# A change to a kernel

A Trainium2 kernel in raw Bass. Each change is traced through the code before it is run; then its result is given, and at the end why.

## The inputs

From the reference program:

~~~python
kernel_name = 'mk_metaformer_d1_conv_nchw512_r4_e4b340'
~~~

The reference program's inputs, by name, type and shape:

~~~text
x: float32 [16, 128, 32, 32]
L0_conv_Wq: float32 [8, 128, 16]
L0_conv_Wk: float32 [8, 128, 16]
L0_conv_Wv: float32 [8, 128, 16]
L0_conv_Wproj: float32 [128, 128]
L0_conv_bproj: float32 [128]
L0_ffn_w_gating: float32 [128, 16]
L0_ffn_w1: float32 [16, 128, 512]
L0_ffn_w2: float32 [16, 512, 128]
~~~

## The kernel

This version passes the check below. Parts that the changes do not touch are left out, as marked.

~~~python
from contextlib import ExitStack
import concourse.bass as bass
from concourse import mybir
FP32 = mybir.dt.float32
F32R = mybir.dt.float32r
BF16 = mybir.dt.bfloat16
I32 = mybir.dt.int32
ALU = mybir.AluOpType
ACT = mybir.ActivationFunctionType
AX = mybir.AxisListType
P = 128
B, C, T = 16, 128, 1024
# ... lines 13 to 15 left out
TB = T // P
HALF = T // 2
SCALE = 1.0 / float(D) ** 0.5
# ... lines 19 to 41 left out
E = 16
HID = 512
HC = HID // P
CAP = T * 2 * 2 // E
GATE_EPS = 1e-9
REG = B * T + P
ROWW = C + 4
SKIP = 1 << 20
BLOCKS = 2 * B * T // P + E
# ... lines 51 to 63 stand in the diff
def wait(eng, sem, value):
    if isinstance(value, int) and value <= 0:
        return
    eng.wait_ge(sem, value)
# ... lines 68 to 75 left out
def metaformer(nc, x, wq, wk, wv, wproj, bproj, wgate, w1, w2, out):
    ctx = ExitStack()
    with ctx:
        def sb(name, shape, dt=FP32):
            return ctx.enter_context(nc.sbuf_tensor("sb_" + name, shape, dt))
        def sem(name):
            return ctx.enter_context(nc.semaphore(name))
        x_v = x.rearrange("b c h w -> b c (h w)")
        out_v = out.rearrange("b c h w -> b c (h w)")
        sorted_rows = nc.dram_tensor("sorted_rows", (E * REG + P, ROWW), FP32, kind="Internal").ap()
        expert_out = nc.dram_tensor("expert_out", (2 * B * T, C), FP32, kind="Internal").ap()
        w2_dram = nc.dram_tensor("w2_dram", (E, HID, C), FP32, kind="Internal").ap()
        table_dram = nc.dram_tensor("table_dram", (2, 3 * P), I32, kind="Internal").ap()
# ... lines 89 to 95 stand in the diff
        qs, ks = stacks[:, 0], stacks[:, 1]
        w2_all = arena_b[:, :].bitcast(FP32).rearrange("p (e c d) -> p e c d", e=E, c=HC)
        arena_c = sb("arena_c", [P, 4 * T + 2 * T])
        parts = arena_c[:, 0:4 * T].rearrange("p (o l t) -> p o l t", o=2, l=2)
        parts_r = arena_c[:, 0:4 * T].bitcast(F32R).rearrange("p (o l t) -> p o l t", o=2, l=2)
        att = arena_c[:, 4 * T:5 * T]
        o_n = arena_c[:, 5 * T:6 * T].rearrange("p (s n d) -> p s n d", s=2, n=HALF // 32)
# ... lines 103 to 107 left out
        w1_blk = cut(WR * HID).rearrange("p (s h) -> p s h", s=WR)
        w2_blk = cut(WR * HID).rearrange("p (s h) -> p s h", s=WR)
        hid = cut(2 * HID).rearrange("p (s h) -> p s h", s=2)
        x1_all = sb("x1_all", [P, B, T])
        x_in = sb("x_in", [P, T])
        xt = sb("xt", [P, TB, P])
        res = sb("res", [P, T])
# ... lines 115 to 117 left out
        rows_i = rows[:, :, :, :].rearrange("p k j w -> p (k j w)").bitcast(I32).rearrange(
# ... lines 119 to 125 left out
        blk_y = arena_d[:, XR * ROWW:XR * ROWW + WR * P].rearrange("p (s d) -> p s d", s=WR)
        blk_xt = arena_d[:, XR * ROWW + WR * P:XR * ROWW + (WR + 2) * P].rearrange("p (s d) -> p s d", s=2)
        blk_dest = arena_d[:, XR * ROWW + (WR + 2) * P:XR * ROWW + (WR + 2) * P + WR].bitcast(I32)
# ... lines 129 to 148 left out
        before = counts[:, 0:TB * 3 * E].rearrange("p (j m e) -> p j m e", j=TB, m=3)
        totals = counts[:, TB * 3 * E:].rearrange("p (m e) -> p m e", m=3)
        small = sb("small", [P, 12, TB])
        kept_n = sb("kept_n", [P, E])
# ... lines 153 to 164 stand in the diff
        ident_b = sb("ident_b", [P, P], BF16)
        ones_b = sb("ones_b", [P, P], BF16)
        tri_b = sb("tri_b", [P, P], BF16)
        mean_m = tok[:, 0, :]
        neg_half = sb("neg_half", [P, TB])
        e_rev = sb("e_rev", [P, TB, E])
        reg_base = sb("reg_base", [P, E])
        part_no = sb("part_no", [P, 1])
        blk_no = sb("blk_no", [P, 3])
        ones_e = sb("ones_e", [P, E])
        iota_i = tok[:, 1:3, :].rearrange("p j c -> p (j c)").bitcast(I32)
# ... lines 176 to 182 left out
        banks = ctx.enter_context(nc.psum_tensor("banks", [P, 8, HALF], FP32))
        ps_score, ps_max = banks[:, 0:RING], banks[:, RING:2 * RING]
        ps_pv, misc = banks[:, 6], banks[:, 7]
        def misc_of(b):
            return banks[:, 4] if b == B - 1 else misc
# ... lines 188 to 204 stand in the diff
        setup_v = sem("setup_v")
        weights_in = sem("weights_in")
        wg_mean = sem("wg_mean")
        x_loaded = sem("x_loaded")
# ... lines 209 to 217 left out
        stacked = [[sem(f"stacked{g}_{l}") for l in range(LAYERS)] for g in range(G)]
# ... lines 219 to 250 left out
        route_b = sem("route_b")
        routed_parts = sem("routed_parts")
        dest_next = sem("dest_next")
        early_counted = sem("early_counted")
# ... lines 255 to 268 left out
        hid_psum = sem("hid_psum")
        hid_done = sem("hid_done")
        y_psum = sem("y_psum")
        dest_copied = sem("dest_copied")
# ... lines 273 to 279 stand in the diff
        out_stored = [sem(f"out_stored{s}") for s in range(2)]
        gp_passed = sem("gp_passed")
        sp_passed = sem("sp_passed")
        dve_passed = sem("dve_passed")
# ... lines 284 to 290 left out
        def _(sp):
# ... lines 292 to 326 left out
            sp.dma_start(bias[:, :], bproj.rearrange("(a c) -> a c", a=1).to_broadcast([P, C])).then_inc(weights_in, 16)
# ... lines 328 to 365 left out
            def load_w1(q):
                es = slice(QUARTER * q, QUARTER * (q + 1))
                sp.wait_ge(pv_done, 32 * (B - 1) + 29 + q)
                sp.dma_start(w1_all[:, es, :], w1_rows[:, es, :]).then_inc(w1_loaded, 16)
            sp.wait_ge(w2_copied_out, 16)
# ... lines 371 to 387 stand in the diff
            load_w1(3)
            sp.wait_ge(setup, SETUP)
            sp.dma_start(sorted_rows[E * REG:E * REG + P, :], pad_row[:, :]).then_inc(pads_written, 16)
            pad_regs = [sp.alloc_register(f"pad{e}") for e in range(E // 2)]
            def pad_half(half):
                sp.reg_load(pad_regs, pad_place[0:1, half * E // 2:(half + 1) * E // 2])
                for reg in pad_regs:
                    row = sp.snap(reg, min_val=0, max_val=E * REG)
                    sp.dma_start(sorted_rows[bass.ds(row, P), :], pad_row[:, :]).then_inc(pads_written, 16)
            sp.wait_ge(tab_in, 16)
            sp.wait_ge(scattered, 256 * EARLY)
            def load_block(r, s, table):
                i = XR * r + s
                row = sp.value_load(table[0:1, 1, i:i + 1] if isinstance(i, int) else table[0:1, 1, bass.ds(i, 1)],
                                    min_val=0, max_val=E * REG)
                wait_apart(sp, sp_passed, y_scaled, i - XR + 1)
# ... lines 404 to 428 stand in the diff
            with sp.Fori(LOAD_ROUND, EARLY_ROUND) as r:
                for s in range(XR):
                    load_block(r, s, tables[1])
            for r in range(EARLY_ROUND, ROUNDS):
# ... lines 433 to 460 stand in the diff
            def step(inst):
                nonlocal n
                n += 1
                inst.then_inc(setup, 1)
            def eye(view, pattern, cm, base_, op, fill):
                gp.wait_ge(setup, n)
                step(nc.gpsimd.affine_select(out=view, in_=view, compare_op=op, fill=fill, base=base_,
# ... lines 468 to 481 left out
            gp.wait_ge(setup, n)
            step(nc.gpsimd.memset(pad_row[:, C:C + 1].bitcast(I32), SKIP))
            at_i = 0
            gp.wait_ge(setup, n)
            for pattern, start, cm, num in (
                ([[0, TB], [-1, E]], E, 0, TB * E), ([[REG, E]], 0, 0, E),
                ([[P, TB], [B * T, 2]], 0, 1, TB * 2), ([[0, 1]], 0, 1, 1), ([[1, 3]], 0, 3, 3),
            ):
                step(nc.gpsimd.iota(iota_i[:, at_i:at_i + num], pattern=pattern, base=start, channel_multiplier=cm))
                at_i += num
            assert n == SETUP, n
            gp.wait_ge(setup, n)
            nc.gpsimd.memset(stacks_f[SIDE + 32:2 * SIDE, 0, :, :, :], 0.0).then_inc(key_rows, 1)
            nc.gpsimd.memset(stacks_f[SIDE + 32:2 * SIDE, 1, :, :, :], 1.0).then_inc(key_rows, 1)
            gp.wait_ge(key_rows, KEY_ROWS)
            def ln_factors(b, which, eps, stats_done, done):
                wait_apart(gp, gp_passed, stats_done, 16 * (b + 1))
                nc.gpsimd.tensor_scalar(ln_var[:, which, :], mean_var[:, which, :, 1], 1.0, eps,
                                        ALU.mult, ALU.add).then_inc(done, 1)
                nc.gpsimd.tensor_scalar(neg_mean[:, which, :], mean_var[:, which, :, 0], -1.0, 0.0,
                                        ALU.mult, ALU.add).then_inc(done, 1)
                wait_apart(gp, gp_passed, done, 3 * b + 2)
                nc.gpsimd.tensor_tensor(out=rstd[:, which, :], in0=ln_var[:, which, :], in1=neg_half[:, :],
                                        op=ALU.pow).then_inc(done, 1)
                wait_apart(gp, gp_passed, done, 3 * b + 3)
            def normalise_x(b):
                ln_factors(b, 0, LN1_EPS, ln1_stats, ln1_scale)
                for j in range(TB):
                    nc.gpsimd.tensor_scalar(xt[:, j, :], xt[:, j, :], neg_mean[:, 0, j:j + 1], rstd[:, 0, j:j + 1],
                                            ALU.add, ALU.mult).then_inc(xt_normed, 1)
            def split_qk(b, i):
                o, half = i // 2, i % 2
                cols = slice(half * HALF, (half + 1) * HALF)
                wait_apart(gp, gp_passed, qk_copied, 4 * b + i + 1)
                nc.gpsimd.tensor_scalar(parts_r[:, o, 0, cols], parts[:, o, 1, cols], 1.0, 0.0, ALU.mult,
                                        ALU.add).then_inc(qk_parts, 1)
                wait_apart(gp, gp_passed, qk_parts, 8 * b + 2 * i + 1)
                nc.gpsimd.tensor_tensor(out=parts_r[:, o, 1, cols], in0=parts[:, o, 1, cols],
                                        in1=parts[:, o, 0, cols], op=ALU.subtract).then_inc(qk_parts, 1)
            def place_v(b, g):
                wait_apart(gp, gp_passed, v_copied, 2 * (b + 1))
                wait_apart(gp, gp_passed, pv_done, 32 * b - 32 + 16 * (g + 1))
                nc.gpsimd.tensor_scalar(v_pad[:, :, HG * g:HG * g + HG, 0:D], v_st[:, :, HG * g:HG * g + HG, :],
                                        1.0, 0.0, ALU.mult, ALU.add).then_inc(v_placed, 1)
            def add_bias(b):
                wait_apart(gp, gp_passed, res_loaded, 16 * (b + 1))
                r3 = res[:, :].rearrange("p (j c) -> p j c", j=TB)
                nc.gpsimd.tensor_tensor(out=r3, in0=r3, in1=bias[:, :].unsqueeze(1).to_broadcast([P, TB, C]),
                                        op=ALU.add).then_inc(res_ready, 1)
            def normalise_tokens(b):
                ln_factors(b, 1, LN2_EPS, ln2_stats, ln2_scale)
                wait_apart(gp, gp_passed, scattered, 256 * b)
                for j in range(TB):
                    yield
                    nc.gpsimd.tensor_scalar(rows[:, 0, j, 0:C], tok[:, j, :], neg_mean[:, 1, j:j + 1],
                                            rstd[:, 1, j:j + 1], ALU.add, ALU.mult).then_inc(rows_normed, 1)
            def fold(out, tile, op, step, after):
                n, src = E // 2, tile
                while n:
                    dst = folds[:, :, 0:n] if n > 1 else out.unsqueeze(2)
# ... lines 542 to 547 left out
            def place_rows(b):
                count = [0]
                def step(inst):
                    inst.then_inc(route_b, 1)
                    count[0] += 1
                def after():
                    wait_apart(gp, gp_passed, route_b, ROUTE_B * b + count[0])
                def over(t):
                    return t.unsqueeze(1).to_broadcast([P, TB, E])
                m1, m2, m2s = (masks[:, :, i, :] for i in range(3))
                wait_apart(gp, gp_passed, cs_taken, b + 1)
                wait_apart(gp, gp_passed, route_a, ROUTE_A * (b + 1))
                step(nc.gpsimd.tensor_tensor(out=tmp[:, :, :], in0=before[:, :, 0, :], in1=m1, op=ALU.mult))
                yield
                after()
                yield from fold(small[:, 8, :], tmp, ALU.add, step, after)
                yield
                after()
                step(nc.gpsimd.tensor_scalar(kept_n[:, :], totals[:, 0, :], float(CAP), None, ALU.min))
                yield
                after()
                step(nc.gpsimd.tensor_tensor(out=tmp2[:, :, :], in0=before[:, :, 1, :], in1=over(kept_n[:, :]),
                                             op=ALU.add))
                yield
                after()
                step(nc.gpsimd.tensor_tensor(out=tmp2[:, :, :], in0=tmp2[:, :, :], in1=m2, op=ALU.mult))
                yield
                after()
                yield from fold(small[:, 9, :], tmp2, ALU.add, step, after)
                yield
                after()
                wait_apart(gp, gp_passed, scattered, 256 * b)
                for k in range(2):
                    step(nc.gpsimd.tensor_scalar(small[:, 8 + k, :], small[:, 8 + k, :], float(CAP), None, ALU.is_lt))
                    yield
                    after()
                    step(nc.gpsimd.tensor_tensor(out=small[:, 10 + k, :], in0=small[:, 3 + k, :], in1=small[:, 7, :],
                                                 op=ALU.mult))
                    yield
                    after()
                    nc.gpsimd.tensor_tensor(out=rows[:, k, :, C + 1], in0=small[:, 10 + k, :],
                                            in1=small[:, 8 + k, :], op=ALU.mult).then_inc(routed_parts, 1)
                    nc.gpsimd.tensor_copy(rows_i[:, k, :, C], dest_f[:, :, k]).then_inc(routed_parts, 1)
                step(nc.gpsimd.tensor_tensor(out=base2[:, :], in0=base[:, :], in1=totals[:, 0, :], op=ALU.add))
                yield
                after()
                for k, mask, start in ((0, m1, base), (1, m2s, base2)):
                    step(nc.gpsimd.tensor_tensor(out=tmp[:, :, :], in0=before[:, :, 2 * k, :], in1=over(start[:, :]),
                                                 op=ALU.add))
                    yield
                    after()
                    step(nc.gpsimd.tensor_tensor(out=tmp[:, :, :], in0=tmp[:, :, :], in1=mask, op=ALU.mult))
                    yield
                    after()
                    yield from fold(small[:, 8 + k, :], tmp, ALU.add, step, after)
                    yield
                    after()
                step(nc.gpsimd.tensor_tensor(out=base[:, :], in0=base2[:, :], in1=totals[:, 2, :], op=ALU.add))
                yield
                after()
                wait_apart(gp, gp_passed, routed_parts, 4 * (b + 1))
                nc.gpsimd.tensor_scalar(dest_f[:, :, :], dest_f[:, :, :], float(T), None,
                                        ALU.add).then_inc(dest_next, 1)
# ... lines 611 to 619 stand in the diff
                    wait(gp, routed, b + 1)
                    wait(gp, rows_copied, 2 * (b + 1))
                if unit is not None:
                    wait(gp, scores_ready, unit)
                nc.gpsimd.indirect_dma_start(
                    out=sorted_rows[:, :], out_offset=bass.IndirectOffsetOnAxis(ap=place[:, k, j:j + 1], axis=0),
                    in_=rows[:, k, j, :], in_offset=None).then_inc(scattered, 16)
            gp.wait_ge(weights_in, WEIGHTS)
            normalise_x(0)
            place_v(0, 0)
            def batch(b, first, last):
# ... lines 631 to 641 left out
                if not first:
                    for _ in normalise_tokens(b - 1):
# ... lines 644 to 646 left out
                        split_qk(b + 1, i)
                    place_v(b + 1, 0)
                add_bias(b)
                if not first:
# ... lines 651 to 657 stand in the diff
                batch(b, b == 0, b == B - 1)
            def scatter_y(r, s):
                wait_apart(gp, gp_passed, y_scaled, XR * r + s + 1)
                wait_apart(gp, gp_passed, dest_copied, XR * r + s + 1)
                nc.gpsimd.indirect_dma_start(
                    out=expert_out[:, :], out_offset=bass.IndirectOffsetOnAxis(ap=blk_dest[:, s % WR:s % WR + 1], axis=0),
                    in_=blk_y[:, s % WR, :], in_offset=None, bounds_check=2 * B * T - 1,
                    oob_is_err=False).then_inc(y_stored[s % WR], 16)
# ... lines 666 to 675 left out
            with gp.Fori(15, BLOCKS // XR) as r:
# ... lines 677 to 679 left out
        def _(act):
# ... lines 681 to 781 left out
            def scale_y(r, s):
                i = XR * r + s
                wait(act, y_stored[s % WR], 16 * (XR // WR * r + s // WR))
                wait(act, y_psum, i + 1)
                nc.scalar.activation(blk_y[:, s % WR, :], ps_o[s % WR], ACT.Copy,
# ... lines 787 to 802 left out
            with act.Fori(7, ROUNDS - 1) as r:
# ... lines 804 to 807 left out
            for s in range(XR):
                if s < XR - 1:
                    copy_block(ROUNDS - 1, s + 1)
                block_relu(ROUNDS - 1, s)
                scale_y(ROUNDS - 1, s - 1)
            scale_y(ROUNDS - 1, XR - 1)
        @block.vector
        def _(dve):
            def take_max(b, m):
# ... lines 817 to 820 left out
                nc.vector.tensor_reduce(out=m_red[:, s % 2, at:at + 1], in_=ps_max[:, m % SLOTS % RING, :], axis=AX.X,
                                        op=ALU.max).then_inc(max_taken, 1)
            def row_maxima(b, s):
# ... lines 824 to 826 left out
                nc.vector.tensor_reduce(out=m_neg[:, s % 2, :],
                                        in_=m_red[:, s % 2, :].rearrange("p (n s) -> p n s", s=2),
                                        axis=AX.X, op=ALU.max, negate=True).then_inc(m_ready, 1)
            def split_m(b, s, step):
# ... lines 831 to 837 left out
                if step == 1:
                    nc.vector.tensor_tensor(out=m_parts[:, :, :, 1, :], in0=neg, in1=m_parts_f[:, :, :, 0, :],
                                            op=ALU.subtract).then_inc(m_split, 1)
            def divide(b, s, step):
# ... lines 842 to 849 left out
                if step == 2:
                    nc.vector.tensor_tensor(out=o_n[:, half, :, D * g:D * (g + 1)], in0=o_t[:, :, 0:D],
                                            in1=o_rec[:, :].unsqueeze(2).to_broadcast([P, HALF // 32, D]),
                                            op=ALU.mult).then_inc(norm_steps, 1)
# ... lines 854 to 865 left out
            def add_residual(b, half):
                cols = slice(half * HALF, (half + 1) * HALF)
                wait(dve, pj_psum, 2 * b + half + 1)
                wait(dve, res_ready, b + 1)
                nc.vector.tensor_tensor(out=x1[:, cols], in0=misc_of(b)[:, :], in1=res[:, cols],
                                        op=ALU.add).then_inc(x1_ready, 1)
            def wide(t, n=E):
                return t.unsqueeze(2).to_broadcast([P, TB, n])
            def choose(b):
# ... lines 875 to 878 left out
                def after():
                    wait(dve, route_a, ROUTE_A * b + count[0])
# ... lines 881 to 883 left out
                nc.vector.tensor_tensor(out=gat[:, :, :], in0=misc_of(b)[:, 0:TB * E].rearrange("p (j e) -> p j e", j=TB),
                                        in1=wide(rstd[:, 1, :]), op=ALU.mult).then_inc(lg_taken, 1)
                wait(dve, lg_taken, b + 1)
                step(nc.vector.tensor_reduce(out=small[:, 0, :], in_=gat[:, :, :], axis=AX.X, op=ALU.max))
                after()
                nc.vector.tensor_tensor(out=gat[:, :, :], in0=gat[:, :, :], in1=wide(small[:, 0, :]),
                                        op=ALU.subtract).then_inc(gate_shifted, 1)
            def choose_experts(b):
# ... lines 892 to 895 left out
                def after():
                    wait(dve, route_a, ROUTE_A * b + count[0])
                m1, m2, m2s = (masks[:, :, i, :] for i in range(3))
                wait(dve, gate_exp, b + 1)
                step(nc.vector.tensor_reduce(out=small[:, 1, :], in_=tmp[:, :, :], axis=AX.X, op=ALU.add))
# ... lines 901 to 905 left out
                step(nc.vector.tensor_tensor(out=gat[:, :, :], in0=tmp[:, :, :], in1=wide(small[:, 2, :]), op=ALU.mult))
                yield
                after()
                for i, mask in ((0, m1), (1, m2)):
                    step(nc.vector.tensor_reduce(out=small[:, 3 + i, :], in_=gat[:, :, :], axis=AX.X, op=ALU.max))
# ... lines 911 to 916 left out
                    step(nc.vector.tensor_tensor(out=tmp[:, :, :], in0=tmp[:, :, :], in1=e_rev[:, :, :], op=ALU.mult))
                    yield
                    after()
                    step(nc.vector.tensor_reduce(out=small[:, 5, :], in_=tmp[:, :, :], axis=AX.X, op=ALU.max))
# ... lines 921 to 926 left out
                    if i == 0:
                        step(nc.vector.tensor_scalar(tmp[:, :, :], mask, -1.0, 1.0, ALU.mult, ALU.add))
                        yield
                        after()
                        step(nc.vector.tensor_tensor(out=gat[:, :, :], in0=gat[:, :, :], in1=tmp[:, :, :],
                                                     op=ALU.mult))
# ... lines 933 to 937 left out
                step(nc.vector.tensor_tensor(out=small[:, 6, :], in0=m1[:, :, 0], in1=m2[:, :, 0], op=ALU.mult))
                yield
                after()
                step(nc.vector.tensor_tensor(out=m2s[:, :, 0], in0=m2[:, :, 0], in1=small[:, 6, :], op=ALU.subtract))
                yield
                after()
                step(nc.vector.tensor_tensor(out=m2s[:, :, 1], in0=m2[:, :, 1], in1=small[:, 6, :], op=ALU.add))
# ... lines 945 to 948 left out
                step(nc.vector.tensor_tensor(out=small[:, 7, :], in0=small[:, 3, :], in1=small[:, 4, :], op=ALU.add))
                yield
                after()
                step(nc.vector.tensor_scalar(small[:, 7, :], small[:, 7, :], GATE_EPS, None, ALU.add))
                yield
                after()
                step(nc.vector.reciprocal(small[:, 7, :], small[:, 7, :]))
                yield
# ... lines 957 to 991 stand in the diff
                yield
                after()
                tab(nc.vector.tensor_single_scalar(blk_n[:, :], blk_n[:, :], 7, op=ALU.logical_shift_right))
                yield
                after()
                tab(nc.vector.memset(begins, 0.0))
                yield
                after()
# ... lines 1000 to 1009 stand in the diff
                yield
                after()
                tab(nc.vector.tensor_tensor_scan(out=ends, data0=ones_3, data1=number, initial=0.0,
# ... lines 1013 to 1035 stand in the diff
                yield
                after()
# ... lines 1038 to 1044 stand in the diff
                    tab(nc.vector.tensor_tensor(out=e_of, in0=e_of, in1=before_of, op=ALU.add))
                    yield
                    after()
                tab(nc.vector.tensor_scalar(before_of, e_of, float(REG), None, ALU.mult))
                yield
                after()
                tab(nc.vector.tensor_tensor(out=row_of, in0=row_of, in1=before_of, op=ALU.add))
                yield
                after()
                tab(nc.vector.tensor_scalar(row_of, row_of, 0.0, None, ALU.max))
# ... lines 1055 to 1057 left out
                tab(nc.vector.tensor_scalar(blk_i[:, 1, :], row_of, float(E * REG), None, ALU.min))
                tab(nc.vector.tensor_scalar(blk_i[:, 0, :], e_of, float(E - 1), None, ALU.min))
                assert tabs[0] == TAB_STEPS * (i + 1), tabs
# ... lines 1061 to 1067 left out
            for dst, num in ((e_rev[:, :, :].rearrange("p j e -> p (j e)"), TB * E), (reg_base[:, :], E),
                             (dest_f[:, :, :].rearrange("p j k -> p (j k)"), TB * 2), (part_no[:, :], 1),
                             (blk_no[:, :], 3)):
                nc.vector.tensor_copy(dst, iota_i[:, at_i:at_i + num]).then_inc(setup_v, 1)
                at_i += num
            nc.vector.tensor_copy(base[:, :], iota_i[:, TB * E:TB * E + E]).then_inc(setup_v, 1)
# ... lines 1074 to 1081 left out
            nc.vector.tensor_tensor(out=wg_c[:, :], in0=misc[:, 0:E], in1=wg_sb[:, :],
                                    op=ALU.subtract).then_inc(setup_v, 1)
            dve.wait_ge(setup_v, 11)
            nc.vector.tensor_scalar(wg_c[:, :], wg_c[:, :], -1.0, None, ALU.mult).then_inc(setup_v, 1)
            for i in range(4):
                o, half = i // 2, i % 2
                cols = slice(half * HALF, (half + 1) * HALF)
                dve.wait_ge(qk_copied, i + 1)
                nc.vector.tensor_copy(parts_r[:, o, 0, cols], parts[:, o, 1, cols]).then_inc(qk_parts, 1)
                dve.wait_ge(qk_parts, 2 * i + 1)
                nc.vector.tensor_tensor(out=parts_r[:, o, 1, cols], in0=parts[:, o, 1, cols], in1=parts[:, o, 0, cols],
                                        op=ALU.subtract).then_inc(qk_parts, 1)
# ... lines 1094 to 1099 left out
            def batch(b, first, last):
                for u in range(SLOTS):
# ... lines 1102 to 1115 left out
                    if not first:
# ... lines 1117 to 1124 left out
                        if u == 38:
                            choose(b - 1)
                        if u == 44:
                            choice = choose_experts(b - 1)
# ... lines 1129 to 1135 stand in the diff
                batch(b, False, False)
            batch(B - 1, False, True)
            for step in range(4):
                divide(B, -1, step)
# ... lines 1140 to 1149 left out
            def copy_weights(i, s, e):
                wait(dve, hid_psum, i - WR + 1)
                nc.vector.tensor_copy(w1_blk[:, s % WR, :], w1_all[:, bass.ds(e, 1), :].rearrange(
                    "p a h -> p (a h)")).then_inc(w1_copied, 1)
                wait(dve, y_psum, i - WR + 1)
                nc.vector.tensor_copy(w2_blk[:, s % WR, :], w2_all[:, bass.ds(e, 1), :, :].rearrange(
                    "p a c d -> p (a c d)")).then_inc(w2_copied, 1)
            def copy_dest(r, s):
                wait(dve, y_stored[s % WR], 16 * (XR // WR * r + s // WR))
# ... lines 1159 to 1172 stand in the diff
                nc.vector.tensor_tensor(out=o_of(b)[:, cols], in0=ps_y(b, half), in1=x1_all[:, b, cols],
                                        op=ALU.add).then_inc(out_ready, 1)
            def blocks(r, count, table, images=None, piece=None):
                experts = experts_of(XR * r + WLEAD, table)
                for s in range(XR):
                    if s < count:
                        copy_weights(XR * r + s + WLEAD, s + WLEAD, experts[s])
                    copy_dest(r, s)
                    if piece is not None:
                        piece(XR * r + s)
                    if images is not None:
                        if s == 0:
                            sum_y(images)
                        if s == 3:
                            add_x1(images, 0)
                            sum_y(images + 1)
                        if s == 4:
                            add_x1(images, 1)
                        if s == 6:
                            add_x1(images + 1, 0)
# ... lines 1193 to 1199 stand in the diff
                if i == 14:
                    norm_means(B - 1, 1, ln2_stats)
                if i == 20:
# ... lines 1203 to 1213 stand in the diff
                copy_weights(s, s, experts[s])
            for r in range(15):
                blocks(r, XR, tables[0], None, last_image)
            with dve.Fori(15, TABLE_ROUND) as r:
                blocks(r, XR, tables[0])
            dve.wait_ge(tab_in, 32)
            with dve.Fori(TABLE_ROUND, EARLY_ROUND) as r:
                blocks(r, XR, tables[1])
# ... lines 1222 to 1230 stand in the diff
                    add_x1(b, half)
        @block.tensor
        def _(pe):
            freed = [None]
# ... lines 1235 to 1404 left out
            def hidden(r, s):
# ... lines 1406 to 1409 left out
                for c in range(HC):
                    last = nc.tensor.matmul(ps_h[:, s % 2, c * P:(c + 1) * P], w1_blk[:, s % WR, c * P:(c + 1) * P],
                                            blk_xt[:, s % 2, :], start=True, stop=True)
                last.then_inc(hid_psum, 1)
            def outputs(i, s):
                wait(pe, hid_done, i + 1)
                wait(pe, w2_copied, i + 1)
                wait(pe, y_scaled, i - WR + 1)
                for c in range(HC):
                    last = nc.tensor.matmul(ps_o[s % WR], hid[:, s % 2, c * P:(c + 1) * P],
                                            w2_blk[:, s % WR, c * P:(c + 1) * P], start=(c == 0), stop=(c == HC - 1))
# ... lines 1421 to 1423 left out
                    transpose_block(r, s + 1)
                hidden(r, s)
                if not first:
                    outputs(XR * r + s - 1, s - 1)
# ... lines 1428 to 1435 stand in the diff
                        last = nc.tensor.transpose(ps_y(b, half)[:, j * P:(j + 1) * P],
                                                   y_of(b, 0)[:, TB // 2 * half + j, :], ident[:, :])
                    last.then_inc(yt_psum, 1)
            pe.wait_ge(m_copied, STAGES * B)
# ... lines 1440 to 1448 left out
            with pe.Fori(7, EARLY_ROUND) as r:
                for s in range(XR):
                    block_steps(r, s, False, False)
            for r in range(EARLY_ROUND, ROUNDS):
# ... lines 1453 to 1464 stand in the diff
_OUTS = [((16, 128, 32, 32), 'float32')]
def kernel(**inputs):
    import numpy as _np
    import concourse.bacc as _bacc
# ... lines 1469 to 1483 left out
~~~

## The check

Each version is built for the chip and then run in the instruction-level simulator with its race detector on. The run must end, and the outputs must be finite and agree with the reference within bounds. A version can fail by a data race, a semaphore race, a deadlock, NaN or inf, wrong values, a read of memory that it has not written, or a refusal by the build. The simulator fills memory that was never written with NaN and refuses most reads of bytes that still belong to an earlier tile.

## Change 1, to the kernel above

~~~diff
--- before.py
+++ after.py
@@ -51,13 +51,15 @@
 XR = 8
 WR = 4
 WLEAD = 3
-TAB_STEPS = 29
+TAB_STEPS = 32
 EARLY = 12
 EARLY_BLOCKS = EARLY * 2 * T // P + E
 EARLY_ROUND = EARLY_BLOCKS // XR + 1
+MIDDLE = 14
+MIDDLE_BLOCKS = MIDDLE * 2 * T // P + E
 ROUNDS = BLOCKS // XR
 FULL_BLOCKS = (EARLY * 2 * T - E * (P - 1)) // P
-LOAD_ROUND, TABLE_ROUND = 18, 19
+LOAD_ROUND, TABLE_ROUND = 19, 20
 assert XR * LOAD_ROUND <= FULL_BLOCKS and XR * TABLE_ROUND + WLEAD <= FULL_BLOCKS
 QUARTER = E // 4
 ROUTE_A, ROUTE_B = 23, 30
@@ -89,7 +91,7 @@
         arena_a = sb("arena_a", [P, PRING * HALF])
         probs = arena_a[:, :].rearrange("p (u t) -> p u t", u=PRING)
         w1_all = arena_a[:, :].rearrange("p (e h) -> p e h", e=E)
-        late_y = arena_a[:, :].rearrange("p (s k j d) -> p s k j d", s=B - EARLY, k=2, j=TB)
+        late_y = arena_a[:, 0:(B - MIDDLE) * 2 * T].rearrange("p (s k j d) -> p s k j d", s=B - MIDDLE, k=2, j=TB)
         arena_b = sb("arena_b", [P, 2 * G * LAYERS * T], F32R)
         stacks = arena_b[:, :].rearrange("p (o g l t) -> p o g l t", o=2, g=G, l=LAYERS)
         stacks_f = arena_b[:, :].bitcast(FP32).rearrange("p (o g l t) -> p o g l t", o=2, g=G, l=LAYERS)
@@ -153,12 +155,13 @@
         base2 = sb("base2", [P, E])
         base = sb("base", [P, E])
         early_base = sb("early_base", [P, E])
+        middle_base = sb("middle_base", [P, E])
         dest_f = sb("dest_f", [P, TB, 2])
         place = sb("place", [P, 2, TB], I32)
         pad_row = sb("pad_row", [P, ROWW])
         pad_place = sb("pad_place", [P, E], I32)
-        blk_f = sb("blk_f", [P, 13 * E + 18 * E + 9])
-        blk_n = sb("blk_n", [P, 3 * E], I32)
+        blk_f = sb("blk_f", [P, 17 * E + 12 * E + 9])
+        blk_n = sb("blk_n", [P, 4 * E], I32)
         blk_i = sb("blk_i", [P, 2, 3], I32)
         tables = [t.bitcast(I32).rearrange("o (n b) -> o n b", n=2) for t in (m_row[0:1, 0:4 * P], x_in[0:1, 0:6 * P])]
         ident = sb("ident", [P, P])
@@ -188,17 +191,17 @@
         ps_h, ps_xt = banks[:, 0:2], banks[:, 6:8]
         ps_o = [banks[:, 2 + s % 2, s // 2 * P:(s // 2 + 1) * P] for s in range(WR)]
         def y_of(b, k):
-            if b >= EARLY:
-                return late_y[:, b - EARLY, k]
+            if b >= MIDDLE:
+                return late_y[:, b - MIDDLE, k]
             if b % 2 == 0:
                 return (tok, xt)[k][:, :, :]
             return v_rows if k == 0 else flat_rows[:, 0:T].rearrange("p (j d) -> p j d", j=TB)
         def o_of(b):
-            if b >= EARLY:
+            if b >= MIDDLE:
                 return x1_all[:, b, :]
             return res[:, :] if b % 2 == 0 else flat_rows[:, T:2 * T]
         def ps_y(b, half):
-            return banks[:, 2 * (b % 2) + half, :] if b >= EARLY else banks[:, 4 + half, :]
+            return banks[:, 2 * (b % 2) + half, :] if b >= MIDDLE else banks[:, 4 + half, :]
         setup = sem("setup")
         key_rows = sem("key_rows")
         w2_copied_out = sem("w2_copied_out")
@@ -273,7 +276,7 @@
         y_scaled = sem("y_scaled")
         y_stored = [sem(f"y_stored{s}") for s in range(WR)]
         y_loaded = [sem(f"y_loaded{s}") for s in range(2)]
-        late_loaded = [sem(f"late_loaded{s}") for s in range(B - EARLY)]
+        late_loaded = [sem(f"late_loaded{s}") for s in range(B - MIDDLE)]
         y_summed = sem("y_summed")
         yt_psum = sem("yt_psum")
         out_ready = sem("out_ready")
@@ -371,17 +374,20 @@
             sp.wait_ge(scores_ready, SLOTS * (B - 1) + SLOTS // 2)
             load_w2(0)
             load_w2(2)
-            def load_table(i, cols):
+            def store_table(i):
                 sp.wait_ge(tab_steps, TAB_STEPS * (i + 1))
                 for n in range(2):
                     sp.dma_start(table_dram[n].rearrange("(p c) -> p c", p=P), blk_i[:, n, :]).then_inc(tab_out, 16)
+            def load_table(i, cols):
                 sp.wait_ge(tab_out, 32 * (i + 1))
                 sp.dma_start(tables[i][:, :, 0:cols], table_dram[:, 0:cols].rearrange("(o n) b -> o n b", o=1)).then_inc(
                     tab_in, 16)
             sp.wait_ge(m_loaded, 16 * SIDES * STAGES * B)
+            store_table(0)
+            load_w1(0)
             load_table(0, 2 * P)
-            for q in range(3):
-                load_w1(q)
+            load_w1(1)
+            load_w1(2)
             sp.wait_ge(scores_ready, SLOTS * B)
             load_w2(1)
             load_w2(3)
@@ -404,25 +410,34 @@
                 wait_apart(sp, sp_passed, dest_copied, i - XR + 1)
                 sp.dma_start(blk_in[:, s, :], sorted_rows[bass.ds(row, P), :]).then_inc(blk_loaded[s], 16)
             def load_y(b):
-                if b < EARLY:
+                if b < MIDDLE:
                     wait(sp, yt_psum, 2 * (b - 1))
                 for k in range(2):
                     sp.dma_start(y_of(b, k), expert_out[k * B * T + b * T:k * B * T + (b + 1) * T, :].rearrange(
                         "(j p) d -> p j d", p=P)).then_inc(
-                            y_loaded[b % 2] if b < EARLY else late_loaded[b - EARLY], 16)
+                            y_loaded[b % 2] if b < MIDDLE else late_loaded[b - MIDDLE], 16)
             def store_out(b):
                 wait(sp, out_ready, 2 * (b + 1))
                 sp.dma_start(out_v[b], o_of(b)).then_inc(out_stored[b % 2], 16)
             for s in range(XR):
                 load_block(0, s, tables[0])
             store_x1(B - 1)
-            with sp.Fori(1, LOAD_ROUND) as r:
+            with sp.Fori(1, 15) as r:
                 for s in range(XR):
                     load_block(r, s, tables[0])
             sp.wait_ge(pads_ready, 1)
-            for half in range(2):
-                pad_half(half)
+            pad_half(0)
+            for s in range(XR):
+                load_block(15, s, tables[0])
+            pad_half(1)
+            for s in range(XR):
+                load_block(16, s, tables[0])
+            store_table(1)
+            for s in range(XR):
+                load_block(17, s, tables[0])
             load_table(1, 3 * P)
+            for s in range(XR):
+                load_block(18, s, tables[0])
             sp.wait_ge(tab_in, 32)
             sp.wait_ge(scattered, 256 * B)
             sp.wait_ge(pads_written, 16 * (E + 1))
@@ -433,28 +448,30 @@
                 b = 2 * (r - EARLY_ROUND)
                 for s in range(XR):
                     load_block(r, s, tables[1])
-                    if s == 4 and b < EARLY:
+                    if s == 4 and b < MIDDLE:
                         for t in range(WR):
-                            sp.wait_ge(y_stored[t], 16 * EARLY_BLOCKS // WR)
+                            sp.wait_ge(y_stored[t], 16 * (EARLY_BLOCKS if b < EARLY else MIDDLE_BLOCKS) // WR)
                         load_y(b)
-                    if s == 5 and 0 < b <= EARLY:
+                    if s == 5 and 0 < b < MIDDLE:
                         store_out(b - 2)
-                    if s == 7 and b < EARLY:
+                    if s == 7 and b < MIDDLE:
                         load_y(b + 1)
                     if s == 1 and b >= 4:
                         store_out(b - 3)
-            store_out(EARLY - 1)
+            store_out(MIDDLE - 3)
             for s in range(WR):
                 sp.wait_ge(y_stored[s], 16 * (BLOCKS // WR))
-            for b in range(EARLY, B):
+            for b in range(MIDDLE, B):
                 load_y(b)
-            for b in range(EARLY, B):
+            store_out(MIDDLE - 2)
+            store_out(MIDDLE - 1)
+            for b in range(MIDDLE, B):
                 for half in range(2):
                     cols = slice(half * HALF, (half + 1) * HALF)
                     sp.wait_ge(out_ready, 2 * b + half + 1)
                     sp.dma_start(out_v[b, :, cols], o_of(b)[:, cols]).then_inc(out_stored[b % 2], 16)
             for s in range(2):
-                sp.wait_ge(out_stored[s], 16 * (B // 2) + 16 * (B - EARLY) // 2)
+                sp.wait_ge(out_stored[s], 16 * (B // 2) + 16 * (B - MIDDLE) // 2)
         @block.gpsimd
         def _(gp):
             n = 0
@@ -611,9 +628,9 @@
                 nc.gpsimd.tensor_copy(place[:, :, :], small[:, 8:10, :]).then_inc(routed, 1)
                 wait_apart(gp, gp_passed, dest_next, b + 1)
                 assert count[0] == ROUTE_B, count
-            def keep_counts():
-                wait(gp, route_b, ROUTE_B * EARLY)
-                nc.gpsimd.tensor_copy(early_base[:, :], base[:, :]).then_inc(early_counted, 1)
+            def keep_counts(images, kept):
+                wait(gp, route_b, ROUTE_B * images)
+                nc.gpsimd.tensor_copy(kept[:, :], base[:, :]).then_inc(early_counted, 1)
             def scatter(b, n, unit=None):
                 k, j = n // TB, n % TB
                 if n == 0:
@@ -651,7 +668,9 @@
                     for _ in place_rows(b - 1):
                         pass
                     if b == EARLY:
-                        keep_counts()
+                        keep_counts(EARLY, early_base)
+                    if b == MIDDLE:
+                        keep_counts(MIDDLE, middle_base)
                     for n in range(16 if last else 8):
                         scatter(b - 1, n, at + 96 + (2 if last else 4) * n)
             for b in range(B):
@@ -957,35 +976,35 @@
                 after()
                 assert count[0] == ROUTE_A, count
             tabs = [0]
-            def list_blocks(i, all_base):
+            def list_blocks(i, mid_base, all_base):
                 def tab(inst):
                     tabs[0] += 1
                     inst.then_inc(tab_steps, 1)
                 def after():
                     dve.wait_ge(tab_steps, tabs[0])
-                counted = blk_f[:, 0:3 * E].rearrange("p (n e) -> p n e", n=3)
-                kinds = blk_f[:, 0:3 * E]
-                begins = blk_f[:, 3 * E:7 * E]
-                number, ends = blk_f[:, 7 * E:10 * E], blk_f[:, 10 * E:13 * E]
-                le = blk_f[:, 13 * E:22 * E].rearrange("p (c e) -> p c e", c=3)
-                lb = blk_f[:, 22 * E:31 * E].rearrange("p (c e) -> p c e", c=3)
-                e_of, before_of, row_of = (blk_f[:, 31 * E + 3 * k:31 * E + 3 * k + 3] for k in range(3))
-                ones_3 = blk_f[:, 13 * E:16 * E]
+                counted = blk_f[:, 0:4 * E].rearrange("p (n e) -> p n e", n=4)
+                kinds = blk_f[:, 0:4 * E]
+                begins = blk_f[:, 4 * E:9 * E]
+                number, ends = blk_f[:, 9 * E:13 * E], blk_f[:, 13 * E:17 * E]
+                le = blk_f[:, 17 * E:29 * E].rearrange("p (c e) -> p c e", c=3)
+                e_of, before_of, row_of = (blk_f[:, 29 * E + 3 * k:29 * E + 3 * k + 3] for k in range(3))
+                ones_3 = blk_f[:, 17 * E:21 * E]
                 def three(t):
-                    return t.unsqueeze(1).to_broadcast([P, 3, 3 * E])
-                dve.wait_ge(early_counted, 1)
+                    return t.unsqueeze(1).to_broadcast([P, 3, 4 * E])
+                dve.wait_ge(early_counted, 2)
                 tab(nc.vector.tensor_tensor(out=counted[:, 0, :], in0=early_base[:, :], in1=reg_base[:, :],
                                             op=ALU.subtract))
                 yield
                 after()
-                tab(nc.vector.tensor_tensor(out=counted[:, 2, :], in0=all_base[:, :], in1=reg_base[:, :],
-                                            op=ALU.subtract))
-                yield
-                after()
+                for k, kept in ((2, mid_base), (3, all_base)):
+                    tab(nc.vector.tensor_tensor(out=counted[:, k, :], in0=kept[:, :], in1=reg_base[:, :],
+                                                op=ALU.subtract))
+                    yield
+                    after()
                 tab(nc.vector.tensor_scalar(counted[:, 1, :], counted[:, 0, :], float(P - 1), None, ALU.add))
                 yield
                 after()
-                tab(nc.vector.tensor_scalar(counted[:, 2, :], counted[:, 2, :], float(P - 1), None, ALU.add))
+                tab(nc.vector.tensor_scalar(counted[:, 2:4, :], counted[:, 2:4, :], float(P - 1), None, ALU.add))
                 yield
                 after()
                 tab(nc.vector.tensor_scalar(blk_n[:, :], kinds, 0.0, None, ALU.add))
@@ -1000,10 +1019,10 @@
                 tab(nc.vector.tensor_copy(kinds, blk_n[:, :]))
                 yield
                 after()
-                tab(nc.vector.tensor_copy(begins[:, E:3 * E], kinds[:, 0:2 * E]))
-                yield
-                after()
-                tab(nc.vector.tensor_tensor(out=number, in0=kinds, in1=begins[:, 0:3 * E], op=ALU.subtract))
+                tab(nc.vector.tensor_copy(begins[:, E:4 * E], kinds[:, 0:3 * E]))
+                yield
+                after()
+                tab(nc.vector.tensor_tensor(out=number, in0=kinds, in1=begins[:, 0:4 * E], op=ALU.subtract))
                 yield
                 after()
                 tab(nc.vector.memset(ones_3, 1.0))
@@ -1013,23 +1032,23 @@
                                                  op0=ALU.mult, op1=ALU.add))
                 yield
                 after()
-                tab(nc.vector.tensor_tensor(out=number, in0=number, in1=begins[:, 0:3 * E], op=ALU.add))
-                yield
-                after()
-                tab(nc.vector.tensor_tensor(out=number, in0=number, in1=begins[:, 1:3 * E + 1], op=ALU.subtract))
+                tab(nc.vector.tensor_tensor(out=number, in0=number, in1=begins[:, 0:4 * E], op=ALU.add))
+                yield
+                after()
+                tab(nc.vector.tensor_tensor(out=number, in0=number, in1=begins[:, 1:4 * E + 1], op=ALU.subtract))
                 yield
                 after()
                 tab(nc.vector.tensor_tensor(out=le, in0=three(ends),
-                                            in1=blk_no[:, :].unsqueeze(2).to_broadcast([P, 3, 3 * E]), op=ALU.is_le))
+                                            in1=blk_no[:, :].unsqueeze(2).to_broadcast([P, 3, 4 * E]), op=ALU.is_le))
                 yield
                 after()
                 tab(nc.vector.tensor_reduce(out=e_of, in_=le, axis=AX.X, op=ALU.add))
                 yield
                 after()
-                tab(nc.vector.tensor_tensor(out=lb, in0=le, in1=three(number), op=ALU.mult))
-                yield
-                after()
-                tab(nc.vector.tensor_reduce(out=before_of, in_=lb, axis=AX.X, op=ALU.add))
+                tab(nc.vector.tensor_tensor(out=le, in0=le, in1=three(number), op=ALU.mult))
+                yield
+                after()
+                tab(nc.vector.tensor_reduce(out=before_of, in_=le, axis=AX.X, op=ALU.add))
                 yield
                 after()
                 tab(nc.vector.tensor_tensor(out=row_of, in0=blk_no[:, :], in1=before_of, op=ALU.subtract))
@@ -1038,7 +1057,7 @@
                 tab(nc.vector.tensor_scalar(row_of, row_of, float(P), None, ALU.mult))
                 yield
                 after()
-                for _ in range(2):
+                for _ in range(3):
                     tab(nc.vector.tensor_scalar(before_of, e_of, float(E), -float(E), ALU.is_ge, ALU.mult))
                     yield
                     after()
@@ -1129,7 +1148,7 @@
                         if u >= 44 and u % UNITS not in BUSY:
                             next(choice, None)
                     if last and u == 88:
-                        for _ in list_blocks(0, early_base):
+                        for _ in list_blocks(0, early_base, early_base):
                             pass
             batch(0, True, False)
             for b in range(1, B - 1):
@@ -1159,14 +1178,14 @@
                 wait(dve, blk_loaded[s], 16 * (r + 1))
                 nc.vector.tensor_copy(blk_dest[:, s % WR:s % WR + 1], blk_in[:, s, C:C + 1].bitcast(I32)).then_inc(dest_copied, 1)
             def sum_y(b):
-                if b < EARLY:
+                if b < MIDDLE:
                     wait(dve, y_loaded[b % 2], 32 * (b // 2 + 1))
                 else:
-                    dve.wait_ge(late_loaded[b - EARLY], 32)
+                    dve.wait_ge(late_loaded[b - MIDDLE], 32)
                 nc.vector.tensor_tensor(out=y_of(b, 0), in0=y_of(b, 0), in1=y_of(b, 1),
                                         op=ALU.add).then_inc(y_summed, 1)
             def add_x1(b, half):
-                if b < EARLY:
+                if b < MIDDLE:
                     wait(dve, out_stored[b % 2], 16 * (b // 2))
                 wait(dve, yt_psum, 2 * b + half + 1)
                 cols = slice(half * HALF, (half + 1) * HALF)
@@ -1193,7 +1212,7 @@
                         if s == 7:
                             add_x1(images + 1, 1)
             choice = choose_experts(B - 1)
-            listed = list_blocks(1, base)
+            listed = list_blocks(1, middle_base, base)
             def last_image(i):
                 if 6 <= i < 14:
                     norm_stats(B - 1, 1, tok_copied, ln2_stats, i - 6)
@@ -1203,11 +1222,11 @@
                     choose(B - 1)
                 if 24 <= i < 48:
                     next(choice, None)
-                if i == 89:
+                if i == 87:
                     dve.wait_ge(routed, B)
                     nc.vector.tensor_scalar(pad_place[:, :], base[:, :], part_no[:, 0:1], None,
                                             ALU.add).then_inc(pads_ready, 1)
-                if 91 <= i < 91 + TAB_STEPS:
+                if 88 <= i < 88 + TAB_STEPS:
                     next(listed, None)
             experts = experts_of(0, tables[0])
             for s in range(WLEAD):
@@ -1222,9 +1241,9 @@
             dve.wait_ge(x1_stored, 16 * B)
             for r in range(EARLY_ROUND, ROUNDS):
                 b = 2 * (r - EARLY_ROUND)
-                blocks(r, XR if r < ROUNDS - 1 else XR - WLEAD, tables[1], b if b < EARLY else None)
-            sum_y(EARLY)
-            for b in range(EARLY, B):
+                blocks(r, XR if r < ROUNDS - 1 else XR - WLEAD, tables[1], b if b < MIDDLE else None)
+            sum_y(MIDDLE)
+            for b in range(MIDDLE, B):
                 if b + 1 < B:
                     sum_y(b + 1)
                 for half in range(2):
@@ -1428,8 +1447,8 @@
             def transpose_y(b):
                 wait(pe, y_summed, b + 1)
                 for half in range(2):
-                    if b >= EARLY:
-                        wait(pe, out_ready, 2 * b - 4 + half + 1 if b > EARLY + 1 else 2 * EARLY)
+                    if b >= MIDDLE:
+                        wait(pe, out_ready, 2 * b - 4 + half + 1 if b > MIDDLE + 1 else 2 * MIDDLE)
                     else:
                         wait(pe, out_ready, 2 * b - 2 + half + 1)
                     for j in range(TB // 2):
@@ -1453,12 +1472,12 @@
                 b = 2 * (r - EARLY_ROUND)
                 for s in range(XR):
                     block_steps(r, s, False, r == ROUNDS - 1 and s == XR - 1)
-                    if s in (3, 6) and b < EARLY:
+                    if s in (3, 6) and b < MIDDLE:
                         transpose_y(b + s // 4)
             outputs(BLOCKS - 1, XR - 1)
             pe.wait_ge(hid_done, BLOCKS)
             pe.wait_ge(y_scaled, BLOCKS)
-            for b in range(EARLY, B):
+            for b in range(MIDDLE, B):
                 transpose_y(b)
 _INS = ['x', 'L0_conv_Wq', 'L0_conv_Wk', 'L0_conv_Wv', 'L0_conv_Wproj', 'L0_conv_bproj', 'L0_ffn_w_gating',
         'L0_ffn_w1', 'L0_ffn_w2']
~~~

### Trace

1. The hunks, in order.
 - Constants: TAB_STEPS 29→32, new MIDDLE=14 and MIDDLE_BLOCKS, LOAD_ROUND/TABLE_ROUND 19/20.
 - `late_y` now covers two images in arena_a.
 - SBUF: `middle_base` added, `blk_f` resized, `blk_n` widened to 4E.
 - `y_of`, `o_of`, `ps_y` and `late_loaded` switch from EARLY to MIDDLE.
 - SP: `load_table` is split into `store_table` and `load_table`, and `load_w1(0)` moves between them. Rounds 15..18 are unrolled around the pads and table 1. The tail loads and stores are renumbered.
 - GPSIMD: `keep_counts` is called twice.
 - DVE: `list_blocks` gets four kinds, the piece indices become 87 and 88, and the tail moves to MIDDLE.
 - PE: `transpose_y` bounds move to MIDDLE.

2. Constants. BLOCKS = 272, ROUNDS = 34, EARLY_BLOCKS = 208, EARLY_ROUND = 27, MIDDLE_BLOCKS = 240. FULL_BLOCKS = (24576−2032)//128 = 176. The assert needs 8·19 = 152 ≤ 176 and 160+3 = 163 ≤ 176, and both hold. SBUF per partition: `middle_base` +64 B, `blk_n` +64 B, `blk_f` 31E+9→29E+9 = −128 B. The net is zero.

3. Does the step count match 32? The tabs are: counted0 (1), kept loop (2,3), +127 twice (4,5), blk_n (6), shift (7), begins (8), kinds (9), copy (10), number (11), ones (12), scan (13), two number steps (14,15), le (16), e_of (17), mult (18), before (19), row_of (20,21), three loop trips (22–27), ×REG (28), add (29), max (30), two blk_i (31,32). That gives 32. The `next` calls run at i = 88..119 and `last_image` reaches i = 15·8−1 = 119. The last two tabs share a segment, so 31 calls emit everything by i = 118.

4. Buffers in `list_blocks`. counted is 0:4E, begins 4E:9E, number 9E:13E, ends 13E:17E, le 17E:29E (3×4E), scalars 29E:29E+9. `ones_3` overlays le, but the scan reads it before le is written, with a tab wait between. `begins[:, 1:4E+1]` reads element 4E, which the memset zeroes and the copy to E:4E leaves alone. The in-place `le` multiply is elementwise. Every operand was written beforehand.

5. Does the arithmetic name the right rows? The sum over finished segments of number+begins−next begins telescopes to ends − begins of the current segment, so row_of is the block's place within its expert. e_of lies in 0..64, and three subtractions of 16 bring 63 to 15 and 64 to 16. For 64 the row is at least 16·REG and is clamped to E·REG, the pad region; the expert is clamped to 15. Table 0 passes early_base for both later bases, so kinds 2 and 3 have zero length, and kinds 0 and 1 match table 1. Switching tables at block 152 or 160 is consistent.

6. Who writes `middle_base`? `keep_counts(MIDDLE, middle_base)` runs in GPSIMD batch 14 after `place_rows(13)`, under `wait(gp, route_b, ROUTE_B * images)` with 14 images. The DVE has `dve.wait_ge(early_counted, 2)`, reached in batch 15 at u = 88. Both increments come from one engine in order, and batch 14 needs nothing from that DVE point. Data and progress both hold.

7. SP's first table: `store_table(0)`, then `load_w1(0)` waiting pv_done 32·15+29 = 509, then the tab_out wait. Could attention need tab_in? The DVE list is emitted inside batch 15, and the printed expert loads come after the batches. No printed PV producer waits on the table. m_row is still guarded by the m_loaded wait above `store_table`. No cycle shows.

8. Do pads race with block loads 15..18? `pad_half` writes sorted_rows at base_e..base_e+127, above all counted rows. Blocks 120..151 are below 176, so they are whole early blocks below early_base. The addresses are disjoint. `scattered >= 256*EARLY` precedes all loads. Pads from both halves are awaited, together with scattered 256·16, before round 19. Table 1: `store_table(1)` waits tab_steps 64, finished at DVE i = 118 in round 14, while SP is past the round 16 loads. Those need only y_scaled through block 135. Then tab_out 64 precedes the read. This ordering closes.

9. The DVE wait `routed, B` moves from i = 89 to 87. Could GPSIMD place image 15 only after scatter_y(88), which needs dest_copied 89? The GPSIMD lines interleaving that placement with rounds 0..14 are left out. The printed producer side ends at i < 48 (`24 <= i < 48`), and `place_rows` has about 30 yields. A placement beginning near 48 would end around 80, but the exact index is not shown. This stays a residual risk.

10. The new last trip is r = 33, b = 12. SP s=1 stores 9. SP s=4 waits y_stored ≥ 16·240/4 = 960, then yt_psum 22, then loads 12. SP s=5 stores 10. SP s=7 waits yt_psum 24 and loads 13. Images 12 and 13 lie in kinds 0..2, at most 240 blocks, so their rows have landed; later blocks write other rows. One store per slot is in flight because `scale_y` waits y_stored before reusing blk_y, so 960 is unambiguous.

11. Progress there. DVE s=0 sums 12, after copy_weights for s=3. PE transposes 12 at s=3 (y_summed 13, out_ready 23 and 24 from round 32). DVE adds at s=3 and s=4, with out_stored[0] ≥ 96 from store 10. Sum 13 at s=3 needs only load 13, whose SP waits rest on round 32. PE transposes 13 at s=6 with out_ready 25, 26. DVE add 13 needs out_stored[1] ≥ 96, hence store 11; `store_out(MIDDLE - 3)` is issued before SP's y_stored 1088 wait. No cycle.

12. The tail. Loads 14 and 15 go to arena_a 0:4096 after every block is stored, so the w1_all reads are finished. They precede `store_out(12)`, so DVE can get `sum_y(14)`. PE waits out_ready 28, hid_done and y_scaled 272, then writes banks 0,1 for image 14 and 2,3 for 15, and nothing else uses them. Images 12 and 13 use banks 4,5 serially, each half guarded by out_ready. The Trainium skill says to guard PSUM by bank × quadrant, and these semaphores do.

13. Final counts. Each parity has 7 whole stores plus 2 half stores = 144. The wait is 128 + 16·2//2 = 144. y_loaded for b = 12 waits 32·7 = 224, matching seven pairs.

14. Weighing. Table arithmetic, buffer reuse, semaphore totals and tail order all close. The riskiest new access is the early load of images 12 and 13 from expert_out, closed by the 960 wait. The only open item is the hidden GPSIMD placement index against i = 87, which would hang if it came late. The forecast is a pass.

Verdict before the run: it passes the check (chance of passing: 81 in 100).

### Result

The version passed the check.

## Why change 1 passed

A near version deadlocked:

~~~text
DeadlockException: Deadlock detected!
simulate(): machine quiescent with 5 timeline(s) still parked — deadlock:
  The program has branches, so an instruction said to be still to come may never run.
  Core 0: SP is stuck at I-3387 (DMACopy, kernel.py:380): tab_steps (Sem160) is 61 and must be >= 64. Everything found on this core that adds to it has run; DVE I-23963 (TensorTensor, kernel.py:1070) is the last in program order.
  Core 0: PE is stuck at I-39211 (EventSemaphore, just before kernel.py:1423): blk_loaded0 (Sem165) is 272 and must be >= 288. SP I-3404 (DMACopy, kernel.py:411) would add 16, but comes 7 instructions after I-3387, where SP is stuck; 9 more instructions would add to it.
[cut]
~~~

From that version to this one:

~~~diff
--- before.py
+++ after.py
@@ -1223,9 +1223,9 @@
                 if 24 <= i < 48:
                     next(choice, None)
-                if i == 89:
+                if i == 87:
                     dve.wait_ge(routed, B)
                     nc.vector.tensor_scalar(pad_place[:, :], base[:, :], part_no[:, 0:1], None,
                                             ALU.add).then_inc(pads_ready, 1)
-                if 91 <= i < 91 + TAB_STEPS:
+                if 88 <= i < 88 + TAB_STEPS:
                     next(listed, None)
             experts = experts_of(0, tables[0])
~~~

The place most likely to break is the longer block list, which DVE emits one piece at a time in a loop of fixed length. `TAB_STEPS = 32`, and the pieces come from `next(listed, None)` inside `last_image`. That function is passed only in `for r in range(15)`, so `i` ends at 119. A yield follows each of the first 30 steps and the last two share a piece, so table 1 needs 31 calls. `if 88 <= i < 88 + TAB_STEPS:` gives 32 calls, 88 to 119, and the 31st falls at i = 118. Table 0 contributes 32 increments and table 1 another 32, so SP's `sp.wait_ge(tab_steps, TAB_STEPS * (i + 1))` meets 64.

The near version began at 91. Only 29 calls (91 to 119) remained, and the message shows 32 + 29 = 61, "must be >= 64", with every adder run. SP stops in `store_table(1)`, so the round 17 loads never issue. `blk_loaded0` therefore stays at 16·17 = 272 while PE waits for 288. The old start of 91 sufficed for the 29-step list.

The pad step moved from 89 to 87, ahead of the list. The deciding rule, that the call window must fit the loop, comes from the code and the message.

On a chip. No chip run of this version is shown, and a pass in the simulator leaves that open.

The trace in hindsight. The forecast was right. Step 3 decided it: it counted 32 steps, 31 calls and a last needed call at i = 118, which is the margin the near version lacked.

Step 8, "need only y_scaled through block 135", is false: the last round 16 load has i = 135 and waits for i − 8 + 1 = 128, so block 127 is the last one needed.



Step 9 rested on left-out GPSIMD lines. The pass settles in the simulator that `routed` arrives in time for i = 87.

To carry over. When a generator drained by a fixed loop gains steps, count its yields and the calls left in that loop, then compare the total increments with the consumer's wait.
